# A change to a kernel

A Trainium2 kernel in raw Bass. Each change is traced through the code before it is run; then its result is given, and at the end why.

## The inputs

From the reference program:

~~~python
kernel_name = 'mk_metaformer_d2_conv_nhwc512_r4_d45907'
~~~

The reference program's inputs, by name, type and shape:

~~~text
x: float32 [8, 24, 24, 128]
L0_conv_wq_w: float32 [16, 128]
L0_conv_wq_b: float32 [16]
L0_conv_wk_w: float32 [16, 128]
L0_conv_wk_b: float32 [16]
L0_conv_wv_w: float32 [16, 128]
L0_conv_wv_b: float32 [16]
L0_conv_out_w: float32 [128, 16]
L0_conv_out_b: float32 [128]
L0_conv_w_bias_table: float32 [24, 24]
L0_ffn_router: float32 [128, 8]
L0_ffn_shared_gate: float32 [128, 64]
L0_ffn_shared_up: float32 [128, 64]
L0_ffn_shared_down: float32 [64, 128]
L0_ffn_W_gate: float32 [8, 128, 64]
L0_ffn_W_up: float32 [8, 128, 64]
L0_ffn_W_down: float32 [8, 64, 128]
L1_conv_Wq: float32 [128, 16]
L1_conv_Wk: float32 [128, 16]
L1_conv_Wv: float32 [128, 128]
L1_conv_gamma: float32 [1]
L1_ffn_switch_w: float32 [16, 128]
L1_ffn_switch_b: float32 [16]
L1_ffn_expert_w: float32 [16, 128, 128]
L1_ffn_expert_b: float32 [16, 128]
~~~

## The kernel

This version passes the check below. Parts that the changes do not touch are left out, as marked.

~~~python
from contextlib import ExitStack
import concourse.bass as bass
from concourse import mybir
F32 = mybir.dt.float32
F32R = mybir.dt.float32r
BF16 = mybir.dt.bfloat16
I32 = mybir.dt.int32
ALU = mybir.AluOpType
ACT = mybir.ActivationFunctionType
AX = mybir.AxisListType
B, S, C = 8, 24, 128
SS = S * S
N = B * SS
P = 128
NT = N // P
# ... lines 16 to 22 left out
SR = P
SLOTS = E1 * 3 * SR
GT = 9
CH = 3 * P
# ... lines 27 to 31 left out
K_COLS = K_N + NT
# ... lines 33 to 46 left out
def metaformer_kernel(nc, A, out):
    ctx = ExitStack()
    with ctx:
# ... lines 50 to 61 left out
        R = sb("R", [P, NT, C])
# ... lines 63 to 65 left out
        NG = NT // GT
# ... lines 67 to 77 left out
        slots = nc.dram_tensor("slots", [2 * SLOTS + N, C], F32, kind="Internal").ap()
# ... lines 79 to 308 left out
        with nc.Block() as block:
            @block.vector
            def _(dve):
# ... lines 312 to 347 left out
                for i in range(2):
                    for j in range(NT // 6):
                        n = NT // 6 * i + j
# ... lines 351 to 356 left out
                stats3(NT // 3 - 1)
# ... lines 358 to 416 left out
            def _(pe):
# ... lines 418 to 428 left out
                for h in range(2):
                    pe.wait_ge(y_in[h], 16 * T96)
                    for j in range(NT // 6):
                        n = NT // 6 * h + j
# ... lines 433 to 443 left out
        V = [sb(f"V{p}", [P, NB_SS, C + 1]) for p in range(2)]
        Q = [sb(f"Q{p}", [97, NB_SS * P], F32R) for p in range(3)]
        K = [sb(f"K{p}", [97, NB_SS * P], F32R) for p in range(3)]
        carry = sb("carry", [P, 2, E1])
        lg2 = sb("lg2", [P, NT, E2])
        mx = [sb(f"mx{p}", [P, NB_SS - 1 + P]) for p in range(2)]
        pt_tiles = [wide0[:, p * NB_SS * NB_SS * P:(p + 1) * NB_SS * NB_SS * P].rearrange("j (k i) -> j k i", k=NB_SS)
                    for p in range(2)]
        nomax = sb("nomax", [33, SS])
        sH = [sb(f"sH{p}", [P, SS], F32R) for p in range(2)]
        sQK = [sb(f"sQK{p}", [P, SS], F32R) for p in range(2)]
        NXE = 9
        xe_all = sb("xe_all", [P, NXE * CH])
        once = sb("once", [P, 2])
        half_mx = sb("half_mx", [P, NB_SS, 2])
        local = ExitStack()
        ctx.callback(local.close)
        xTH, xTL = wide1, wide2
        lm3, lg3 = sems("lm3"), sems("lg3")
        tr3, xt3, xl3 = (sem(n) for n in "tr3 xt3 xl3".split())
        dve3b, ex3, spl3, cps3, cH3, sl3 = (
            sem(n) for n in "dve3b ex3 spl3 cps3 cH3 sl3".split())
        wz3 = late_sem("wz3")
        cs, cin, cin0 = late_sems("cs", 3), late_sems("cin"), late_sem("cin_first")
        cT = lsb("cT", [E2, N])
        CB = [0, 1, 4, 5, 6, 7]
        TB = 4
        TH = NT // 2
        EARLY = TH // TB
        d8, ex8 = ([a[:, h * TH:(h + 1) * TH] for h in range(2)] for a in (
            lsb("d8", [P, NT, E2]), lsb("ex8", [P, NT, E2])))
        weights = lsb("weights", [P, NT, E2])
        w8 = [lsb(f"w8_{k}", [P, TH, E2]) for k in range(3)]
        col = [lsb(f"col{k}", [P, TH]) for k in range(2)]
        def wide(c):
            return c[:].unsqueeze(2).to_broadcast([P, TH, E2])
        def first_max(d, v, oh, tmp, m):
            pri = konst[:, K_PRI:K_PRI + E2].unsqueeze(1).to_broadcast([P, TH, E2])
            d.did(nc.vector.tensor_tensor(tmp[:], v, wide(m), ALU.is_equal))
            d.wait()
            d.did(nc.vector.tensor_tensor(tmp[:], tmp[:], pri, ALU.mult))
            d.wait()
            d.did(nc.vector.tensor_reduce(m[:], tmp[:], AX.X, ALU.max))
            d.wait()
            d.did(nc.vector.tensor_tensor(oh[:], tmp[:], wide(m), ALU.is_equal))
            d.wait()
        def choose(d, h):
            lg = lg2[:, h * TH:(h + 1) * TH, :]
            d.did(nc.vector.tensor_reduce(col[0][:], lg, AX.X, ALU.max))
            d.wait()
            nc.vector.tensor_tensor(d8[h], lg, wide(col[0]), ALU.subtract).then_inc(sl3, 1)
            first_max(d, lg, w8[0], w8[2], col[0])
            d.eng.wait_ge(sl3, h + 1)
            d.did(nc.vector.scalar_tensor_tensor(lg, w8[0][:], -1.0e30, d8[h], ALU.mult, ALU.add))
            d.wait()
            d.did(nc.vector.tensor_reduce(col[1][:], lg, AX.X, ALU.max))
            d.wait()
            first_max(d, lg, w8[1], w8[2], col[1])
            d.did(nc.vector.tensor_tensor(w8[0][:], w8[0][:], w8[1][:], ALU.add))
        def weigh(d, h):
            d.eng.wait_ge(ex3, h + 1)
            d.did(nc.vector.tensor_reduce(col[0][:], ex8[h], AX.X, ALU.add))
            d.wait()
            d.did(nc.vector.reciprocal(col[1][:], col[0][:]))
            d.did(nc.vector.tensor_tensor(w8[1][:], w8[0][:], ex8[h], ALU.mult))
            d.wait()
            nc.vector.tensor_tensor(weights[:, h * TH:(h + 1) * TH], w8[1][:], wide(col[1]),
                                    ALU.mult).then_inc(spl3, 1)
        cB = [pt_tiles[0][:, 0:E2 // 2, 0:CH], pt_tiles[1][:, 0:E2 // 2, P:P + CH]]
        def spread(sp, c, first=0, done=None):
            at = slice(CH * c, CH * (c + 1))
            by_half = combine_w[:, at].rearrange("(k two) n -> two k n", two=2)
            end = E2 // 2 if done is None else first + 1
            for half in range(2):
                sp.dma_start(cB[c % 2][H2 * half:H2 * (half + 1), first:end],
                             by_half[half:half + 1, first:end].to_broadcast([H2, end - first, CH])
                             ).then_inc(cin[c % 2] if done is None else done, 16)
        WB = (0, 4, 5, 6) + (4,) * (NT // TB - EARLY)
        def store_weights(sp, first, end, done):
            at = slice(first * TB * P, end * TB * P)
            sp.wait_ge(cH3, end)
# ... lines 525 to 530 stand in the diff
                dve.wait_ge(tr3, 3 * (g - 1))
                for t in range(GT):
                    ins = nc.vector.tensor_scalar(xn[g % 2][:, t, :], R[:, GT * g + t, :], sm[g][:, 4, t:t + 1],
                                                  rstd[g][:, t:t + 1], ALU.subtract, ALU.mult)
                    if t % 3 == 2:
                        ins.then_inc(xn3[g % 2], 1)
            def low_halves3(g):
                for u in range(3 * g, 3 * g + 3):
                    dve.wait_ge(xt3, u + 1)
                    at = slice(CH * u, CH * (u + 1))
                    nc.vector.tensor_tensor(xTL[:, at], bank[CB[u % 6]][:, :CH], xTH[:, at].bitcast(F32),
                                            ALU.subtract).then_inc(xl3, 1)
            def keep_logits(g):
                u = 3 * g + 2
                dve.wait_ge(lm3[u % 2], u // 2 + 1)
                nc.vector.tensor_copy(lg2[:, GT * g:GT * (g + 1), :],
                                      bank[2 + g % 2][:, :GT * E2].rearrange("p (t e) -> p t e", e=E2)
                                      ).then_inc(lg3[g % 2], 1)
            low_halves3(0)
            apply(2)
            low_halves3(1)
            keep_logits(0)
            apply(3)
            keep_logits(1)
            dve.wait_ge(lg3[1], 1)
            d = Steps(dve, dve3b)
            choose(d, 0)
            weigh(d, 0)
            for g in range(2, NG):
                low_halves3(g)
                keep_logits(g)
            dve.wait_ge(lg3[1], 2)
            choose(d, 1)
            return d
        def weights_copy(act, b):
            act.wait_ge(cps3, b + 1)
            nc.scalar.activation(cT[:, b * TB * P:(b + 1) * TB * P], bank[WB[b]][:E2, :], ACT.Copy).then_inc(cH3, 1)
        def router_scalar(act):
            for i in range(TRIPS3):
                for u in range(6):
                    q, n = u % 2, 3 * i + u // 2
                    if (i, u) == (1, 2):
                        act.wait_ge(sl3, 1)
                        nc.scalar.activation(ex8[0], d8[0], ACT.Exp).then_inc(ex3, 1)
                    act.wait_ge(tr3, 6 * i + u + 1)
                    if n:
                        act.wait_ge(lm3[q], n)
                    nc.scalar.activation(xTf[q][:], bank[CB[u]][:, :CH], ACT.Copy)
                    nc.scalar.activation(xTH[:, slice(CH * (6 * i + u), CH * (6 * i + u + 1))], bank[CB[u]][:, :CH],
                                         ACT.Copy).then_inc(xt3, 1)
                    if (i, u) == (1, 4):
                        weights_copy(act, 0)
            for b in range(1, EARLY):
                weights_copy(act, b)
            act.wait_ge(sl3, 2)
            nc.scalar.activation(ex8[1], d8[1], ACT.Exp).then_inc(ex3, 1)
            nc.scalar.activation(once[0:1, 0:1], konst[0:1, K_ID:K_ID + 1], ACT.Silu)
        def weights_transposed(b):
            for t in range(TB):
                last = nc.tensor.transpose(bank[WB[b]][:E2, t * P:(t + 1) * P], weights[:, b * TB + t, :], ident)
            last.then_inc(cps3, 1)
        def router_tensor(pe):
            def logits(i, u):
                q = u % 2
                pe.wait_ge(xt3, 6 * i + u + 1)
                if u % 3 == 0 and i:
                    pe.wait_ge(lg3[u // 3], i)
                for t in range(3):
                    k = 3 * (u % 3) + t
                    last = nc.tensor.matmul(bank[2 + u // 3][:, k * E2:(k + 1) * E2], xTf[q][:, t * P:(t + 1) * P],
                                            rt2[:], start=True, stop=True)
                last.then_inc(lm3[q], 1)
            for i in range(TRIPS3):
                for u in range(6):
                    pe.wait_ge(xn3[u // 3], 3 * i + u % 3 + 1)
                    if i:
                        pe.wait_ge(xl3, u + 1)
                    for t in range(3):
                        last = nc.tensor.transpose(bank[CB[u]][:, t * P:(t + 1) * P],
                                                   xn[u // 3][:, 3 * (u % 3) + t, :], ident)
                    last.then_inc(tr3, 1)
                    if u:
                        logits(i, u - 1)
                    if (i, u) == (1, 4):
                        pe.wait_ge(spl3, 1)
                        pe.wait_ge(xl3, 7)
                        weights_transposed(0)
                logits(i, 5)
            pe.wait_ge(xl3, CHUNKS - 1)
            for b in range(1, EARLY):
                weights_transposed(b)
            pe.wait_ge(xl3, CHUNKS)
            pe.wait_ge(lg3[0], 2)
            pe.wait_ge(lg3[1], 2)
        s4 = [wstage[:, q * CH:(q + 1) * CH] for q in range(2)]
        t4 = [xe_all[:, q * CH:(q + 1) * CH] for q in range(2)]
        h4 = [xe_all[:, (2 + q) * CH:(3 + q) * CH] for q in range(3)]
        y4 = [xTf[p][:] for p in range(2)]
        g_ps, u_ps, s_ok, t_ok, h_ok, dn, yS, zt, R_ok = (
            late_sem(n) for n in "g_ps u_ps s_ok t_ok h_ok dn yS zt R_ok".split())
        zrow = xe_all[:, 5 * CH:9 * CH].rearrange("p (t c) -> p t c", c=C)
        z4, zf4 = late_sem("z4"), late_sem("zf4")
        t_ps, t_hi, t_lo, qkh, shh, sth, k6 = (late_sem(n) for n in "t_ps t_hi t_lo qkh shh sth k6".split())
        qk_in = late_sems("qk_in")
        eh_ps, eh_mx, mx0 = (late_sem(n) for n in "eh_ps eh_mx mx0".split())
        hT, lT = wide1, wide2
        GN = GT * P
        ZFILLS = SLOTS // (SR * 12) + NT // 12
        CHUNKS = N // CH
        UNITS = CHUNKS * NB2
        LAG = 3
        def shared(u):
            return u % NB2 == NB2 - 1
        def pair(u):
            return (NB2 - 1) * (u // NB2) + u % NB2
        def pair_unit(v):
            return v // (NB2 - 1) * NB2 + v % (NB2 - 1)
        def rows(u):
            return H2 if shared(u) else P
        STATS_AT, RSTD_AT, NORM_AT = (20, 37), (25, 42), (28, 46)
        FIRST_T, FIRST_QK = (32, 34, 36), (38, 40, 42, 44)
        FIRST_E = ((46, 4), (47, 7), (48, 4), (50, 4), (52, 4), (52, 7), (54, 4), (56, 4), (57, 7), (58, 4))
        JB = [(k * P, min(P, SS - k * P)) for k in range(NB_SS)]
        def energy_halves(u):
            return [j for j, (at, _) in enumerate(FIRST_E) if at == u]
        def halves_in(b, u):
            return max((j + 1 for j, (at, b_) in enumerate(FIRST_E) if b_ == b and at < u), default=0)
        FILLS, QK_FILLS = 27, 15
        LATE_W = (4, 6, 8, 10, 12)
        def rows_to(sp, n):
            q = n % 3
            sp.dma_start(Q[q][0:64, :SS].bitcast(F32), sQK[n % 2][0:64, :].bitcast(F32)).then_inc(qk_in[n % 2], 16)
            sp.dma_start(K[q][0:64, :SS].bitcast(F32), sQK[n % 2][64:128, :].bitcast(F32)).then_inc(qk_in[n % 2], 16)
        def moe_gpsimd(pool):
                z = Steps(pool, k0)
                firsts = [(K[q][:], 0.0) for q in range(3)] + [(Q[q][64:97, :], 0.0) for q in range(3)]
                firsts += [(Q[q][r:r + 1, :], -1.0) for q in range(3) for r in (64, 96)]
                firsts += [(Q[q][:, SS:], 0.0) for q in range(3)]
                firsts += [(V[p][64:P, NB_SS - 1, :C], 0.0) for p in range(2)]
                firsts += [(V[p][:, :, C:C + 1], 1.0) for p in range(2)] + [(carry[:], 0.0)]
                firsts += [(mx[p][:], 0.0) for p in range(2)] + [(nomax[:], 0.0)]
                firsts += [(pt_tiles[p][64:P, NB_SS - 1, :], 0.0) for p in range(2)]
                firsts += [(pt_tiles[0][:, :, SS:], 0.0), (pt_tiles[1][:, :, :P - SS % P], 0.0)]
                for u in range(UNITS):
                    if shared(u):
                        continue
                    v, c = pair(u), u // NB2
                    if u == 0:
                        pool.wait_ge(cin0, 32)
                    else:
                        pool.wait_ge(cin[c % 2], 32 * (c // 2 + 1))
                    pool.wait_ge(s_ok, u + 1)
# ... lines 683 to 691 stand in the diff
                    elif v > 8 and z.n < len(firsts) and u - 1 not in RSTD_AT:
                        ap, value = firsts[z.n]
                        pool.wait_ge(t_ok, v + 1)
                        z.did(nc.gpsimd.memset(ap.bitcast(F32), value))
                        z.wait()
# ... lines 697 to 702 stand in the diff
                spread(sp, 0, 1)
                store_weights(sp, 1, EARLY, cs[1])
                sp.wait_ge(cs[1], 16)
                spread(sp, 1)
                sp.wait_ge(t_ok, NB2 - 1)
                spread(sp, 2)
                store_weights(sp, EARLY, NT // TB, cs[2])
# ... lines 710 to 716 stand in the diff
                    if c in (CHUNKS - 3, CHUNKS - 2):
                        n = c - CHUNKS + 3
# ... lines 719 to 731 stand in the diff
        def moe_tensor(pe):
                def product3(o, w, at):
                    nc.tensor.matmul(o, gu_w[0][:, w], xTH[:, at], start=True, stop=False)
                    nc.tensor.matmul(o, gu_w[0][:, w], xTL[:, at], start=False, stop=False)
                    return nc.tensor.matmul(o, gu_w[1][:, w], xTH[:, at], start=False, stop=True)
                def feed(u):
                    c, k = divmod(u, NB2)
                    tokens = slice(CH * c, CH * (c + 1))
                    if u >= 2:
                        pe.wait_ge(s_ok, u - 1)
                        if shared(u - 2):
                            pe.wait_ge(h_ok, u - 1)
                    product3(bank[u % 2][:, :CH], slice(2 * k * P, (2 * k + 1) * P), tokens).then_inc(g_ps, 1)
                    if not shared(u):
                        v = pair(u)
                        if v >= 2:
                            pe.wait_ge(h_ok, pair_unit(v - 2) + 1)
                        product3(bank[2 + v % 2][:, :CH], slice((2 * k + 1) * P, (2 * k + 2) * P), tokens).then_inc(u_ps, 1)
                def down(u):
                    c, k = divmod(u, NB2)
                    o, q = bank[5 + c % 2][:, :CH], u % 3
                    if k == 0 and c >= 2:
                        pe.wait_ge(yS, c - 1)
                    pe.wait_ge(h_ok, u + 1)
                    nc.tensor.matmul(o, wd[:, k, :], h4[q], start=k == 0, stop=k == NB2 - 1).then_inc(dn, 1)
                def first_transposes(c):
                    pe.wait_ge(xn5, 1)
                    if c:
                        pe.wait_ge(t_lo, c)
                    for t in range(3):
                        last = nc.tensor.transpose(bank[4][:, t * P:(t + 1) * P], xn[0][:, 3 * c + t, :], ident)
                    last.then_inc(t_ps, 1)
                def first_qk(n, h):
                    pe.wait_ge(t_lo, 3)
                    if n or h:
                        pe.wait_ge(sth, 2 * n + h)
                    w = slice(W_QK, W_QK + C)
                    o = bank[4][:, :HALF]
                    at = slice(n * SS + h * HALF, n * SS + (h + 1) * HALF)
                    nc.tensor.matmul(o, gu_w[0][:, w], hT[:, at], start=True, stop=False)
                    nc.tensor.matmul(o, gu_w[0][:, w], lT[:, at], start=False, stop=False)
                    nc.tensor.matmul(o, gu_w[1][:, w], hT[:, at], start=False, stop=True).then_inc(qkh, 1)
                def first_energy(j):
                    u, b = FIRST_E[j]
                    k, h = divmod(j, 2)
                    if j == 0:
                        pe.wait_ge(qk_in[0], 32)
                        pe.wait_ge(sth, 4)
                    if halves_in(b, u):
                        pe.wait_ge(eh_mx, halves_in(b, u))
                    if b == 7:
                        pe.wait_ge(R_ok, u // NB2 - 1)
                    nc.tensor.matmul(bank[b][:, :HALF], K[0][:, k * P:(k + 1) * P], Q[0][:, h * HALF:(h + 1) * HALF],
                                     start=True, stop=True).then_inc(eh_ps, 1)
                def first_row():
                    pe.wait_ge(mx0, 1)
                    for k, (i0, _) in enumerate(JB):
                        last = nc.tensor.transpose(psum[1][:, i0:i0 + P], mx[0][:, k:k + P], ident)
                    last.then_inc(mT, 1)
                def back(c):
                    pe.wait_ge(yS, c + 1)
                    if c:
                        pe.wait_ge(R_ok, c)
                    if c < CHUNKS - 1 and halves_in(7, NB2 * (c + 1) + LAG + 1):
                        pe.wait_ge(eh_mx, halves_in(7, NB2 * (c + 1) + LAG + 1))
                    for t in range(3):
                        last = nc.tensor.transpose(bank[7][:, t * P:(t + 1) * P], y4[c % 2][:, t * P:(t + 1) * P], ident)
                    last.then_inc(zt, 1)
                pe.wait_ge(wz3, 1)
                for u in range(UNITS + LAG):
                    if u < UNITS:
                        feed(u)
                    if u >= LAG:
                        down(u - LAG)
                    c, k = divmod(u - LAG - 1, NB2)
                    if k == 0 and c >= 1:
                        back(c - 1)
                    if u in LATE_W:
                        b = EARLY + LATE_W.index(u)
                        pe.wait_ge(spl3, 2)
# ... lines 812 to 944 left out
        gidx = sb("gidx", [P, NT], I32)
        prob = sb("prob", [P, NT])
# ... lines 947 to 990 left out
        xe = [xe_all[:SR, e * CH:(e + 1) * CH].rearrange("p (t c) -> p t c", c=C) for e in range(NXE)]
        fetched = [xn[0][:], xn[1][:], wide0[:, GT * C:2 * GT * C].rearrange("p (t c) -> p t c", c=C)]
        xeT = [wide0[:, 2 * GT * C + q * CH:2 * GT * C + (q + 1) * CH] for q in range(NBANK)]
        spare = wide0[:SR, 2 * GT * C + NBANK * CH:]
# ... lines 995 to 1011 left out
        rows_in = slots[0:SLOTS, :].rearrange("(e p t) c -> e p t c", e=E1, t=3)
        rows_out = slots[SLOTS + N:, :].rearrange("(e p t) c -> e p t c", e=E1, t=3)
# ... lines 1014 to 1048 left out
        with nc.Block() as block:
            @block.gpsimd
            def _(pool):
# ... lines 1052 to 1064 left out
                def scatter(g, ts):
                    if ts[0] == 0:
                        pool.wait_ge(sx6, g + 1)
                    for t in ts:
                        nc.gpsimd.indirect_dma_start(
                            slots, bass.IndirectOffsetOnAxis(sidx[g % 2][:, t:t + 1], 0),
# ... lines 1071 to 1083 left out
                pool.wait_ge(zf4, 16 * ZFILLS)
# ... lines 1085 to 1095 left out
                for t in range(GT * ROUTED):
                    nc.gpsimd.indirect_dma_start(
                        fetched[t // GT][:, t % GT, :], None, slots,
                        bass.IndirectOffsetOnAxis(gidx[:, t:t + 1], 0)).then_inc(ga8[t // 3], 16)
            @block.sync
            def _(sp):
# ... lines 1102 to 1128 left out
                put_dense(31, NT, 2)
# ... lines 1130 to 1133 left out
            def _(dve):
# ... lines 1135 to 1237 left out
                def place_index(g):
# ... lines 1239 to 1244 left out
                    trash = konst[:, K_N:K_N + NT][:, at]
# ... lines 1246 to 1254 left out
                    r.did(nc.vector.scalar_tensor_tensor(gidx[:, at], c[:, 5, :n], float(SLOTS + N), c[:, 6, :n],
# ... lines 1256 to 1275 left out
                for n in range(B):
                    stats = n + 2 if n in (0, 1) else behind(n, 3)
                    for k in range(NB_SS):
# ... lines 1279 to 1284 left out
                        if stats is not None and k < 3:
# ... lines 1286 to 1289 left out
                            elif k == 0 and stats < 2:
# ... lines 1291 to 1297 left out
                        if n == B - 2:
# ... lines 1299 to 1301 left out
                            elif k == 1:
                                route_slot(0)
                            elif k == 3:
# ... lines 1305 to 1376 left out
                def experts7(first, end):
                    for e in range(first, end):
# ... lines 1379 to 1381 left out
                        nc.vector.tensor_tensor(ye[e % NYE], bank[YE_AT[e % 2]][:SR, :CH].rearrange("p (t c) -> p t c", c=C),
                                                eb[:SR, e:e + 1, :].to_broadcast([SR, 3, C]), ALU.add).then_inc(ye7, 1)
# ... lines 1384 to 1422 left out
                add_expert_bias(35, NT, 5, 2)
# ... lines 1424 to 1426 left out
            def _(act):
# ... lines 1428 to 1530 left out
                for e in range(E1):
# ... lines 1532 to 1535 left out
                    nc.scalar.activation(xeT[q], bank[TR_AT[e % 2]][:, :3 * SR], ACT.Copy).then_inc(xt7, 1)
# ... lines 1537 to 1546 left out
            def _(pe):
# ... lines 1548 to 1753 left out
                def product(e):
# ... lines 1755 to 1757 left out
                    for t in range(3):
                        last = nc.tensor.matmul(bank[YE_AT[e % 2]][:SR, t * C:(t + 1) * C],
                                                xeT[e % NBANK][:, t * SR:(t + 1) * SR], ew[:, e, :], start=True, stop=True)
# ... lines 1761 to 1764 left out
                for e in range(E1):
# ... lines 1766 to 1768 left out
                    for t in range(3):
                        last = nc.tensor.transpose(bank[TR_AT[e % 2]][:, t * SR:(t + 1) * SR], xe[e % NXE][:, t, :], ident[:SR, :SR])
# ... lines 1771 to 1798 left out
                weights_across(35, NT, 5)
# ... lines 1800 to 1802 left out
                expert_bias(35, NT, 5)
# ... lines 1804 to 1806 left out
def constants():
# ... lines 1808 to 1822 left out
    k[:, K_EB:K_EB + E1] = np.arange(E1) * 3 * SR
    k[:, K_N:K_N + NT] = SLOTS + np.arange(NT)[None, :] * P + row[:, None]
# ... lines 1825 to 1861 left out
~~~

## The check

Each version is built for the chip and then run in the instruction-level simulator with its race detector on. The run must end, and the outputs must be finite and agree with the reference within bounds. A version can fail by a data race, a semaphore race, a deadlock, NaN or inf, wrong values, a read of memory that it has not written, or a refusal by the build. The simulator fills memory that was never written with NaN and refuses most reads of bytes that still belong to an earlier tile.

## Change 1, to the kernel above

~~~diff
--- before.py
+++ after.py
@@ -525,6 +525,9 @@
             sp.dma_start(combine_w[:, at], cT[:, at]).then_inc(done, 16)
         def router_gpsimd():
             nc.gpsimd.memset(wd[H2:P, NB2 - 1, :], 0.0).then_inc(wz3, 1)
+            nc.gpsimd.wait_ge(wz3, 1)
+            nc.gpsimd.memset(zrow, 0.0).then_inc(z4, 1)
+            nc.gpsimd.wait_ge(z4, 1)
         def router_vector(dve):
             def apply(g):
                 dve.wait_ge(rs3, g + 1)
@@ -683,9 +686,7 @@
                     if v >= 2:
                         pool.wait_ge(h_ok, pair_unit(v - 2) + 1)
                     nc.gpsimd.tensor_tensor(t4[v % 2], cB[c % 2][:, u % NB2, :], s4[u % 2], ALU.mult).then_inc(t_ok, 1)
-                    if v == 8:
-                        nc.gpsimd.memset(zrow, 0.0).then_inc(z4, 1)
-                    elif u in RSTD_AT:
+                    if u in RSTD_AT:
                         g = RSTD_AT.index(u)
                         pool.wait_ge(var5, g + 1)
                         norm_rstd(GT, g, P, rs5)
@@ -697,6 +698,10 @@
                 assert z.n == len(firsts) == FILLS
                 z.wait()
         def moe_sync(sp):
+                sp.wait_ge(z4, 1)
+                for k in range(ZFILLS):
+                    sp.dma_start(slots[k * P * 12:(k + 1) * P * 12, :].rearrange("(p t) c -> p t c", t=12),
+                                 zrow).then_inc(zf4, 16)
                 store_weights(sp, 0, 1, cs[0])
                 sp.wait_ge(cs[0], 16)
                 spread(sp, 0, 0, cin0)
@@ -710,7 +715,6 @@
                 sp.wait_ge(t_ok, 2 * (NB2 - 1))
                 spread(sp, 3)
                 sp.wait_ge(cs[2], 16)
-                sp.wait_ge(z4, 1)
                 for c in range(4, CHUNKS):
                     sp.wait_ge(t_ok, (NB2 - 1) * (c - 1))
                     spread(sp, c)
@@ -719,13 +723,6 @@
                         sp.wait_ge(k0, QK_FILLS)
                         sp.wait_ge(sth, 2 * (n + 1))
                         rows_to(sp, n)
-                    for k in range(4 * (c - 4), min(4 * (c - 3), SLOTS // (SR * 12))):
-                        sp.dma_start(slots[k * SR * 12:(k + 1) * SR * 12, :].rearrange("(p t) c -> p t c", t=12),
-                                     zrow[:SR]).then_inc(zf4, 16)
-                    if c - 8 in range(NT // 12):
-                        first = SLOTS + (c - 8) * P * 12
-                        sp.dma_start(slots[first:first + P * 12, :].rearrange("(p t) c -> p t c", t=12),
-                                     zrow).then_inc(zf4, 16)
                 sp.wait_ge(zf4, 16 * ZFILLS)
                 for done in early_sems:
                     sp.sem_clear(done)
~~~

### Trace

1. The diff, in order.
 - `router_gpsimd`: after the `wd` memset it adds a wait on `wz3`, a memset of `zrow` raising `z4`, and a wait on `z4`.
 - `moe_gpsimd`: the `v == 8` branch with the `zrow` memset goes, so `elif u in RSTD_AT` becomes `if`.
 - `moe_sync` head: a wait `z4 >= 1`, then `ZFILLS` DMAs from `zrow` into `slots`, each adding 16 to `zf4`.
 - `moe_sync` middle: the old `wait_ge(z4, 1)` goes.
 - `moe_sync` loop: the two groups of fills inside `for c in range(4, CHUNKS)` go.

2. Names first: is everything defined when `router_gpsimd` runs? Its text stands before `zrow = xe_all[:, 5 * CH:9 * CH]` and `z4, zf4 = late_sem("z4"), late_sem("zf4")`. The sibling `router_tensor` uses `CHUNKS`, which is also assigned after those lines, so these bodies are meant to run later, from a later Block at call lines that are left out. The closure then finds both names. `nc.gpsimd.wait_ge` goes to the same engine as the `nc.gpsimd.memset` beside it.

3. Which bytes does the earlier memset touch? CH = 3*128 = 384, and `xe_all` is [128, 9*384] = [128, 3456]. `zrow` takes columns 1920 to 3455, 1536 columns = 12*128, which fits the `(t c)` view with t = 12. `t4` takes 0 to 767. `h4` takes (2+q)*384 for q = 0..2, columns 768 to 1919. The ranges meet at 1920 and do not overlap, so neither the products on Pool nor the `h4` data touch `zrow`.

4. Does the router use those columns? `xTH, xTL = wide1, wide2`, and `y4` is `xTf`. None is cut from `xe_all`. The other printed user is `xe`.

5. Could the earlier write meet an owner from before? `xe_all` is allocated after the first Block, and may lie on bytes given back there; the allocator lines and the close of the earlier stack are left out. The first Block stands wholly before this allocation, and the conv loop on PE waits for its input with `pe.wait_ge(y_in[h], 16 * T96)`. Nothing printed shows an access still running into these bytes. This is the least visible point of the change.

6. The semaphore on Pool. `wz3` goes to 1 by the `wd` memset; Pool waits for 1, and `moe_tensor` waits for 1 too. It has one increment, so both waits are met by the same one. `z4` goes to 1 by the `zrow` memset, its only increment now that the `v == 8` one is gone. Pool and SP both wait for 1. No wait can be met by two different increments. The Trainium skill's GPSIMD reference says that consecutive Pool instructions are no barrier between the cores; here each memset is followed by a wait on its own completion, so that warning is answered.

7. The Pool loop without `v == 8`. With NB2 blocks per chunk the former branch was taken once. What happens at v = 8 now? If that u is not in `RSTD_AT = (25, 42)`, control reaches `elif v > 8`, which is false at 8, and nothing is done. If u were 25 or 42 the old code would have skipped a `norm_rstd`, which the passing version cannot afford as the waits on `rs5` need both. So the count of `firsts` handled is the same, and `assert z.n == len(firsts) == FILLS` still holds at 27. No wait was inside the removed branch.

8. The rows covered. N = 8*576 = 4608, NT = 36, NT // 12 = 3. One fill covers 128*12 = 1536 rows. The old first group ran k = 0 to SLOTS // 1536 - 1 from row 0; the second began at SLOTS and covered 3*1536 = 4608 = N rows. The new loop runs `ZFILLS = SLOTS // (SR * 12) + NT // 12` trips without a break, from row 0. Is the join exact? SLOTS = E1*384, so it needs E1 divisible by 4. E1's value is left out. If it were not divisible, the old code would leave the last expert rows below SLOTS unfilled, although `rows_in` spans all of `slots[0:SLOTS]` and the empty places of an expert need finite data. The passing version therefore points to divisibility. Then the last trip ends at SLOTS + 4608 = SLOTS + N, inside `2 * SLOTS + N`.

9. The legality of a fill. Destination `(p t) c -> p t c` with t = 12 has shape [128, 12, 128]; `zrow` has the same. SR = P, so dropping `zrow[:SR]` changes nothing. Both are F32, with no cast, on the SP queue. Each partition moves contiguous runs, far below 65,535 descriptors per engine.

10. The order of fills against other accesses to `slots`. Fills read `zrow` after `z4 >= 1`. `zf4` reaches 16*ZFILLS, and both `sp.wait_ge(zf4, 16 * ZFILLS)` at the end of `moe_sync` and `pool.wait_ge(zf4, 16 * ZFILLS)` later on Pool ask for the full total. As the Trainium skill's DMA page puts it, only the full count means that all data landed, and a partial sum shared by DMAs says nothing; every wait here is for the full sum. The scatters follow that wait, and loads into `xe` read `slots` only later. An earlier use of the DRAM tensor is not among the printed lines.

11. Does moving the SP wait forward make a cycle? SP now blocks on `z4` before `store_weights(sp, 0, 1, cs[0])`. Pool reaches the `zrow` memset after only `wz3`, which it raises itself; it needs nothing from `moe_sync`. Later Pool waits on `cin0`, which comes after the fills are issued. SP does not wait for the fills to complete before `store_weights`. There is no cycle; the first spread is only delayed.

12. Did the removed SP wait carry another order? After `cs[2]`, the loop starts with `sp.wait_ge(t_ok, (NB2 - 1) * (c - 1))`; for c = 4 that is 3*(NB2 - 1). Reuse of `cB[c % 2]` by spread 4 needs the products of chunk 2, which is exactly that count. For the last c = 11 it is 10*(NB2 - 1), covering chunk 9. `rows_to` has its own waits on `k0` and `sth`. `z4` guarded `zrow` only.

13. Are the semaphores clean at the earlier time? `z4` and `zf4` come from `late_sem`, like `wz3`, which is already raised one instruction earlier in the same function. `early_sems` are cleared after the `zf4` wait; that list is left out, but its place after the wait is unchanged.

14. Weighing: the ranges, counts and waits all close on printed lines. The riskiest new access is the Pool memset of `zrow` at the start of the router, on bytes that may have had an earlier owner; the allocation after the first Block closes it as far as is shown, and the disjoint columns 1920 to 3455 close it against `t4` and `h4`. The join at SLOTS is second. The forecast is that the version will pass.

Verdict before the run: it passes the check (chance of passing: 82 in 100).

### Result

The version passed the check.

## Why change 1 passed

A near version failed with a data race:

~~~text
RaceCondition: Serialization hazard (Pool instruction with Q7 core 4 writing SBUF partitions 64-79 then Pool instruction with Q7 core 0 writing SBUF partitions 64-79): the earlier instruction is Pool instruction #29 and engine Pool is only synchronized with Pool instructions through #28 when the current instruction issues; two Q7 cores both reading, or both writing, the same 16 SBUF partitions at the same time can corrupt data and hang the Pool engine (seen on trn2 hardware). Make the Pool engine wait for the earlier instruction's completion before it issues the current one.
Earlier instruction:
[cut]
~~~

From that version to this one:

~~~diff
--- before.py
+++ after.py
@@ -525,6 +525,8 @@
             sp.dma_start(combine_w[:, at], cT[:, at]).then_inc(done, 16)
         def router_gpsimd():
+            nc.gpsimd.memset(wd[H2:P, NB2 - 1, :], 0.0).then_inc(wz3, 1)
+            nc.gpsimd.wait_ge(wz3, 1)
             nc.gpsimd.memset(zrow, 0.0).then_inc(z4, 1)
-            nc.gpsimd.memset(wd[H2:P, NB2 - 1, :], 0.0).then_inc(wz3, 1)
+            nc.gpsimd.wait_ge(z4, 1)
         def router_vector(dve):
             def apply(g):
~~~

The place most likely to break is the pair of Pool memsets in `router_gpsimd`. `wd[H2:P, NB2 - 1, :]` starts partway up the partitions, while `zrow` covers all of them from 0. In a Pool compute instruction the cores are counted from the operand's start partition, so partitions 64-79 belong to core 4 in the `zrow` memset and to core 0 in the `wd` memset; the message implies that `H2` is 64.

The near version issued `zrow`, then `wd`, with no wait. Its message names core 4 writing, then core 0 writing, with the earlier one, Pool instruction #29 (likely the `zrow` memset), not waited for. The printed version issues `wd` first, then `nc.gpsimd.wait_ge(wz3, 1)`, then `zrow`, so the same pair is ordered; `nc.gpsimd.wait_ge(z4, 1)` orders `zrow` against later Pool work.

The GPSIMD page of the Trainium skill adds that consecutive Pool instructions are no barrier. In the passing kernel before the change, the `zrow` memset came at `v == 8`, after `s_ok` waits, likely ordered through the tensor engine's `pe.wait_ge(wz3, 1)`.

On a chip. No chip run of this version is shown, and a pass in the simulator leaves that open.

The trace in hindsight. The forecast was right. Step 6 decided it: each memset is followed by a wait on its own completion. It did not note that the two operands start at different partitions, which makes two writes dangerous and not only a read after a write. Step 14 claims too much when it says that the ranges, counts and waits all close on printed lines. Steps 2, 5 and 13 rested on left-out lines: where the router bodies are called, which bytes `xe_all` reuses, and how `late_sem` and `early_sems` work. Step 8 inferred that `E1` is divisible by 4. The pass settles these for the simulator: no race on early `zrow` bytes, no semaphore race, no hang, and no failure from the fill ranges.

To carry over. When a Pool memset moves next to another Pool instruction, compare the start partitions of both operands; if they differ and the ranges overlap, look for a Pool wait on the first one's completion between them, even when the two write unrelated buffers.
